# A change to a kernel

A Trainium2 kernel in raw Bass. Each change is traced through the code before it is run; then its result is given, and at the end why.

## The inputs

From the reference program:

~~~python
kernel_name = 'mk_adaln_attn_ffn_d1_seqx_r4_bd2cd5'
~~~

The reference program's inputs, by name, type and shape:

~~~text
x: float32 [16, 256, 256]
itok_B_0_8: int32 [16]
itok_B_0_15: int32 [16]
L0_cond_W1: float32 [10, 256, 64]
L0_cond_b1: float32 [10, 64]
L0_cond_W2: float32 [10, 64, 256]
L0_cond_b2: float32 [10, 256]
L0_cond_gamma: float32 [10, 256]
L0_cond_beta: float32 [10, 256]
L0_attn_segment_pos: int32 [2, 512]
L0_attn_Wq: float32 [256, 256]
L0_attn_Wk: float32 [16, 256]
L0_attn_Wv: float32 [16, 256]
L0_attn_Wf: float32 [256, 256]
L0_attn_bf: float32 [256]
L0_cond2_fc1_w: float32 [1024, 256]
L0_cond2_fc1_b: float32 [1024]
L0_cond2_fc2_w: float32 [192, 1024]
L0_cond2_fc2_b: float32 [192]
L0_cond2_experts_w: float32 [16, 64, 1024]
L0_cond2_experts_b: float32 [16, 64]
L0_ffn_w1_w: float32 [1024, 256]
L0_ffn_w1_s: float32 [1024]
L0_ffn_w2_w: float32 [1024, 256]
L0_ffn_w2_s: float32 [1024]
L0_ffn_h1_w: float32 [1024, 1024]
L0_ffn_h1_s: float32 [1024]
L0_ffn_h2_w: float32 [1024, 1024]
L0_ffn_h2_s: float32 [1024]
L0_ffn_w3_w: float32 [256, 1024]
L0_ffn_w3_s: float32 [256]
~~~

## The kernel

This version passes the check below. Parts that the changes do not touch are left out, as marked.

~~~python
from contextlib import ExitStack
import numpy as np
import concourse.bass as bass
from concourse import mybir
F32 = mybir.dt.float32
F32R = mybir.dt.float32r
BF16 = mybir.dt.bfloat16
I32 = mybir.dt.int32
U32 = mybir.dt.uint32
ALU = mybir.AluOpType
ACT = mybir.ActivationFunctionType
AX = mybir.AxisListType
P = 128
B, T, D = 16, 256, 256
KD = D // P
NT = T // P
TOK = B * T
L, A = 10, 64
NH, HD = 16, 16
NP = NH // 2
SLOT = 64
HID = 1024
KH = HID // P
E, PART = 16, 64
SHARED = D - PART
EPS = 1e-5
QSCALE = HD ** -0.5
HEAD = 1
HEAD_STARTED = "xa_split expert_split y_ready yc_split out_ready unit_mm prod_ready act_ready y_stored c_act out_stored".split()
TW = 512
TILES = TOK // TW
BT = TW // T
W1_AT = 0
W2_AT = W1_AT + KD * HID
H1_AT = W2_AT + KD * HID
H2_AT = H1_AT + KH * HID
W3_AT = H2_AT + KH * HID
FFN_COLS = W3_AT + KH * D
LATE = (2, 5)
C_UNITS = 4 * KH + KD
FILLS = 6
CHECK = FFN_COLS // TILES
def max_fill(f):
    return (0, 4 * f, 4) if f < 2 else (1, 2 * (f - 2), 2)
def score_fill(f):
    if f in LATE:
        return 4 * LATE.index(f), 4, P, P
    return 2 * [0, 1, None, 2, 3][f], 2, 0, 0
def build(nc, x_t, x_tok, lang, expert, cond_w1, cond_w2, cond_vec, w_qv, w_k, w_f, b_f, ident_d, mask_d, sel_d,
          fc1_w, fc1_b, fc2_w, fc2_b, exp_w, exp_b, ffn_d, ffn_s, out_t):
    ctx = ExitStack()
    with ctx:
        def sb(name, shape, dt=F32, where=ctx):
            return where.enter_context(nc.sbuf_tensor(name, shape, dt))
        def sem(name):
            return ctx.enter_context(nc.semaphore(name))
        bank = [ctx.enter_context(nc.psum_tensor(f"bank{i}", [P, 512], F32)) for i in range(4)]
        pair_bank = [ctx.enter_context(nc.psum_tensor(f"pair{i}", [P, 2, 512], F32)) for i in range(2)]
        ring = bank[0:2]
        side = bank[2:4]
        banks = [b[:, :] for b in bank] + [b[:, i, :] for b in pair_bank for i in range(2)]
        ffn_scratch = nc.dram_tensor("ffn_scratch", (P, FFN_COLS), F32).ap()
        x1_scratch = nc.dram_tensor("x1_scratch", (P, KD, TOK), F32).ap()
        y_scratch = nc.dram_tensor("y_scratch", (P, KD, TOK), F32).ap()
        ffn_w = sb("ffn_w", [P, FFN_COLS], F32R)
        fc1_bias = sb("fc1_bias", [P, KH])
        fc2_bias = sb("fc2_bias", [P, 1 + BT])
# ... lines 68 to 71 left out
        SC_W1, SC_W2, SC_H1, SC_H2 = (scales[:, i * KH:(i + 1) * KH] for i in range(4))
        SC_W3 = scales[:, 4 * KH:4 * KH + KD]
# ... lines 74 to 148 left out
        g_raw = sb("g_raw", [P, 2, TW], F32, two)
# ... lines 150 to 157 left out
        yc_hi = sb("yc_hi_b", [P, KD, TW], F32R, three)
        yc_lo = sb("yc_lo_b", [P, KD, TW], F32R, three)
        h_hi = [sb(f"h{i}_hi", [P, KH, TW], F32R, three) for i in range(2)]
        h_lo = [sb(f"h{i}_lo", [P, KH, TW], F32R, three) for i in range(2)]
        sil = sb("sil", [P, 2, TW], F32, three)
        h_raw = sb("h_raw", [P, 2, TW], F32, three)
        resid2 = sb("resid2", [P, KD, TW], F32, three)
        outs = sb("outs", [P, KD, TW], F32, three)
        three.close()
        block = ctx.enter_context(nc.Block())
        def is_first(n):
            return isinstance(n, int) and n == 0
        def is_last(n):
            return isinstance(n, int) and n == B - 1
        def settle(eng, name):
            eng.sem_inc(s[name], 1)
        @block.sync
        def _(sp):
# ... lines 176 to 188 left out
            def load_resid(b):
                if not is_first(b):
                    sp.wait_ge(s["x1_out"], KD * b)
                sp.dma_start(resid[:, :, :], x_t[:, :, bass.ds(b * T, T)]).then_inc(s["resid_loaded"], 16)
            def store_x1(b):
                sp.wait_ge(s["x1_out"], KD * (b + 1))
                sp.dma_start(x1_scratch[:, :, bass.ds(b * T, T)], x1[:, :, :]).then_inc(s["x1_stored"], 16)
# ... lines 196 to 205 left out
            sp.dma_start(fc2_raw, fc2_w).then_inc(s["raw_loaded"], 16)
            sp.dma_start(fc1_bias[:, :], fc1_b).then_inc(s["raw_loaded"], 16)
            sp.dma_start(scales[:, :], ffn_s).then_inc(s["raw_loaded"], 16)
            load_front(1)
            sp.dma_start(ffn_scratch, ffn_d).then_inc(s["ffn_copied"], 16)
            sp.wait_ge(s["ffn_copied"], 16)
            sp.dma_start(ffn_w[:, :].bitcast(F32), ffn_scratch).then_inc(s["ffn_loaded"], 16)
            with sp.Fori(0, B - 2) as b:
                load_front(b + 2)
                store_x1(b)
# ... lines 216 to 221 left out
            def load_expert(t):
                for j in range(BT):
                    e = sp.value_load(expert[0:1, bass.ds(t * BT + j, 1)], min_val=0, max_val=E - 1)
                    sp.dma_start(exp_raw[:, j], exp_w[bass.ds(e, 1)].rearrange("a p k h -> p (a k) h")).then_inc(s["expert_loaded"], 16)
                    sp.dma_start(fc2_bias[SHARED - P:P, 1 + j:2 + j], exp_b[bass.ds(e, 1)].rearrange("a p o -> p (a o)")).then_inc(s["bias_loaded"], 16)
            sp.dma_start(fc2_bias[:, 0:1], fc2_b[0]).then_inc(s["bias_loaded"], 16)
            for j in range(BT):
                sp.dma_start(fc2_bias[0:SHARED - P, 1 + j:2 + j], fc2_b[1, 0:SHARED - P]).then_inc(s["bias_loaded"], 16)
            with sp.Fori(0, TILES) as t:
                sp.wait_ge(s["xa_split"], HEAD + t)
                sp.dma_start(xa[:, :, :], x1_scratch[:, :, bass.ds(t * TW, TW)]).then_inc(s["xa_loaded"], 16)
                sp.wait_ge(s["expert_split"], HEAD + 2 * t)
                settle(sp, "sp_settled")
                sp.wait_ge(s["y_ready"], HEAD + 3 * t)
                settle(sp, "sp_settled")
                load_expert(t)
                sp.wait_ge(s["y_ready"], HEAD + 3 * (t + 1))
                sp.dma_start(y_scratch[:, :, bass.ds(t * TW, TW)], y[:, :, :]).then_inc(s["y_stored"], 16)
            sp.wait_ge(s["y_stored"], HEAD + 16 * TILES)
            sp.wait_ge(s["phase2_over"], 4)
            with sp.Fori(0, TILES) as t:
                sp.wait_ge(s["yc_split"], HEAD + t)
                sp.dma_start(yc[:, :, :], y_scratch[:, :, bass.ds(t * TW, TW)]).then_inc(s["yc_loaded"], 16)
                sp.wait_ge(s["out_ready"], HEAD + KD * t)
                sp.dma_start(resid2[:, :, :], x1_scratch[:, :, bass.ds(t * TW, TW)]).then_inc(s["resid2_loaded"], 16)
                sp.wait_ge(s["out_ready"], HEAD + KD * (t + 1))
                sp.dma_start(out_t[:, :, bass.ds(t * TW, TW)], outs[:, :, :]).then_inc(s["out_stored"], 16)
            sp.wait_ge(s["out_stored"], HEAD + 16 * TILES)
        @block.gpsimd
        def _(pool):
            for name in HEAD_STARTED:
                pool.sem_inc(s[name], HEAD)
            nc.gpsimd.memset(q_parts[:, :, :, :], 0.0).then_inc(s["const_made"], 1)
            nc.gpsimd.memset(m2[:, :, :, :], 0.0).then_inc(s["const_made"], 1)
# ... lines 256 to 264 left out
            def rstd_of(n):
                pool.wait_ge(s["veps_ready"], n + 1)
                if isinstance(n, int) and n == 0:
                    pool.wait_ge(s["const_made"], 6)
                nc.gpsimd.tensor_tensor(rstd[:, :], veps[:, :], half[:, :], ALU.pow).then_inc(s["rstd_ready"], 1)
            def high_again(n, t):
                pool.wait_ge(s["q_hi"], NT * n + t + 1)
                settle(pool, "pool_settled")
                nc.gpsimd.tensor_copy(q_parts[:, t, :, 2 * HD:3 * HD], q_parts[:, t, :, 0:HD]).then_inc(s["q_again"], 1)
            def split_fc():
                pool.wait_ge(s["raw_loaded"], 64)
                nc.gpsimd.tensor_copy(fc1_hi[:, :, :], fc1_raw.rearrange("p (k h) -> p k h", k=KD)).then_inc(s["split_step"], 1)
                nc.gpsimd.tensor_copy(fc2a_hi[:, :, :], fc2_raw[:, :, 0:P]).then_inc(s["split_step"], 1)
                for j in range(BT):
                    nc.gpsimd.tensor_copy(fc2b_hi[:, :, j, 0:SHARED - P], fc2_raw[:, :, P:SHARED]).then_inc(s["split_step"], 1)
                pool.wait_ge(s["split_step"], 2 + BT)
                nc.gpsimd.tensor_tensor(fc1_lo[:, :, :], fc1_raw.rearrange("p (k h) -> p k h", k=KD), fc1_hi[:, :, :].bitcast(F32), ALU.subtract).then_inc(s["fc_split"], 1)
                nc.gpsimd.tensor_tensor(fc2a_lo[:, :, :], fc2_raw[:, :, 0:P], fc2a_hi[:, :, :].bitcast(F32), ALU.subtract).then_inc(s["fc_split"], 1)
                for j in range(BT):
                    nc.gpsimd.tensor_tensor(fc2b_lo[:, :, j, 0:SHARED - P], fc2_raw[:, :, P:SHARED], fc2b_hi[:, :, j, 0:SHARED - P].bitcast(F32), ALU.subtract).then_inc(s["fc_split"], 1)
# ... lines 285 to 300 left out
            def causal(b, f):
                pool.wait_ge(s["exp_done"], FILLS * b + f + 1)
                settle(pool, "pool_settled")
                first = score_fill(f)[0]
                v = p1[:, first // 4] if f in LATE else p0[:, first // 2]
                v = v.rearrange("p a c t -> p (a c) t")[:, :, 0:P]
                nc.gpsimd.affine_select(out=v, in_=v, compare_op=ALU.is_ge, fill=0.0, base=0,
                                        pattern=[[0, v.shape[1]], [1, P]], channel_multiplier=-1).then_inc(s["masked"], 1)
            def back(b, more):
                move(b)
                if more:
                    rstd_of(b + 1)
                    high_again(b + 1, 0)
                for f in range(FILLS):
                    causal(b, f)
                if more:
                    high_again(b + 1, 1)
# ... lines 318 to 320 left out
            back(B - 1, False)
            pool.wait_ge(s["fc_split"], 2 + BT)
            pool.wait_ge(s["masked"], FILLS * B)
            pool.sem_inc(s["phase1_over"], 1)
            pool.wait_ge(s["phase1_over"], 4)
            with pool.Fori(0, TILES) as t:
                pool.wait_ge(s["expert_loaded"], 16 * BT * (t + 1))
                pool.wait_ge(s["unit_mm"], HEAD + (KH + KD) * t)
                settle(pool, "pool_settled")
                for j in range(BT):
                    nc.gpsimd.tensor_copy(fc2b_hi[:, :, j, SHARED - P:P], exp_raw[:, j]).then_inc(s["expert_hi"], 1)
                pool.wait_ge(s["expert_hi"], BT * (t + 1))
                for j in range(BT):
                    nc.gpsimd.tensor_tensor(fc2b_lo[:, :, j, SHARED - P:P], exp_raw[:, j], fc2b_hi[:, :, j, SHARED - P:P].bitcast(F32), ALU.subtract).then_inc(s["expert_split"], 1)
            pool.wait_ge(s["expert_split"], HEAD + BT * TILES)
            pool.sem_inc(s["phase2_over"], 1)
        @block.scalar
        def _(act):
            def hidden(n):
                act.wait_ge(s["hidden_mm"], n + 1)
                nc.scalar.activation(h_t[0:A, :], side[0][0:A, 0:T], ACT.Relu, bias=vec[0:A, 4:5]).then_inc(s["hidden_out"], 1)
            def affine(n):
                act.wait_ge(s["norm_t_mm"], n + 1)
                for k in range(KD):
                    last = nc.scalar.activation(norm_t[:, k, :], side[1][:, k * T:(k + 1) * T], ACT.Identity,
                                                bias=vec[:, 2 + k:3 + k], scale=vec[:, k:k + 1])
                last.then_inc(s["norm_t_out"], 1)
            def queries_out(b, t):
                act.wait_ge(s["q_t_mm"], 4 * b + 2 * t + 1)
                nc.scalar.activation(q_t[:, 0:4, t * P:(t + 1) * P], ring[0][:, :].rearrange("p (c t) -> p c t", c=4),
                                     ACT.Copy).then_inc(s["q_t_act"], 1)
            def exponential(b, f):
                act.wait_ge(s["score_mm"], FILLS * b + f + 1)
                first = score_fill(f)[0]
                dst = p1[:, first // 4] if f in LATE else p0[:, first // 2]
                nc.scalar.activation(dst.rearrange("p a c t -> p a (c t)"), pair_bank[f % 2][:, :, :], ACT.Exp).then_inc(s["exp_done"], 1)
            def attention_out(b):
                act.wait_ge(s["att_t_mm"], b + 1)
                nc.scalar.activation(att_t[:, :, :], side[0][:, :].rearrange("p (k t) -> p k t", k=KD), ACT.Copy).then_inc(s["att_t_out"], 1)
            def back(b, prev, more):
                queries_out(b, 0)
                queries_out(b, 1)
# ... lines 363 to 378 left out
            affine(0)
            act.wait_ge(s["fc_split"], 2 + BT)
            back(0, False, True)
            with act.Fori(1, B - 1) as b:
                back(b, True, True)
            back(B - 1, True, False)
            attention_out(B - 1)
            act.wait_ge(s["att_t_out"], B)
            act.sem_inc(s["phase1_over"], 1)
            act.wait_ge(s["phase1_over"], 4)
            with act.Fori(0, TILES) as t:
                for m in range(KH):
                    act.wait_ge(s["unit_mm"], HEAD + (KH + KD) * t + m + 1)
                    if m >= 2:
                        act.wait_ge(s["act_ready"], HEAD + KH * t + m - 1)
                    else:
                        act.wait_ge(s["act_ready"], HEAD + KH * t)
                    nc.scalar.activation(g_raw[:, m % 2, :], bank[m % 4][:, :], ACT.Gelu, bias=fc1_bias[:, m:m + 1]).then_inc(s["raw_ready"], 1)
            act.wait_ge(s["raw_ready"], KH * TILES)
            act.sem_inc(s["phase2_over"], 1)
            act.wait_ge(s["phase2_over"], 4)
            with act.Fori(0, TILES) as t:
                for m in range(KH):
                    act.wait_ge(s["c_mm"], C_UNITS * t + 2 * m + 1)
                    if m >= 2:
                        act.wait_ge(s["prod_ready"], HEAD + KH * t + m - 1)
                    else:
                        act.wait_ge(s["prod_ready"], HEAD + KH * t)
                    nc.scalar.activation(sil[:, m % 2, :], bank[(2 * m) % 4][:, :], ACT.Silu, scale=SC_W1[:, m:m + 1]).then_inc(s["sil_ready"], 1)
                for layer in range(2):
                    for m in range(KH):
                        g = 2 * KH + layer * KH + m
                        act.wait_ge(s["c_mm"], C_UNITS * t + g + 1)
                        act.wait_ge(s["c_ready"], 3 * KH * t + (1 + layer) * KH + m - 1)
                        sc = (SC_H1, SC_H2)[layer]
                        nc.scalar.activation(h_raw[:, m % 2, :], bank[g % 4][:, :], ACT.Gelu, scale=sc[:, m:m + 1]).then_inc(s["c_act"], 1)
        @block.vector
        def _(dve):
            def add_adapted(n):
                dve.wait_ge(s["adapted_mm"], n + 1)
                nc.vector.tensor_tensor(u[:, :, :], side[1][:, :].rearrange("p (t d) -> p t d", t=NT), xtok[:, :, :], ALU.add).then_inc(s["u_out"], 1)
                dve.wait_ge(s["u_out"], n + 1)
                for t in range(NT):
                    nc.vector.bn_stats(stats[:, t, :], u[:, t, :]).then_inc(s["stats_ready"], 1)
                dve.wait_ge(s["stats_ready"], NT * (n + 1))
                settle(dve, "dve_settled")
                for t in range(NT):
                    nc.vector.bn_aggr(moments[:, t, :], stats[:, t, :]).then_inc(s["moments_ready"], 1)
                dve.wait_ge(s["moments_ready"], NT * (n + 1))
                nc.vector.tensor_scalar(veps[:, :], moments[:, :, 1], EPS, None, ALU.add).then_inc(s["veps_ready"], 1)
            def normalise(n):
                dve.wait_ge(s["rstd_ready"], n + 1)
                for t in range(NT):
                    nc.vector.tensor_scalar(norm[:, t, :], u[:, t, :], moments[:, t, 0:1], rstd[:, t:t + 1],
                                            ALU.subtract, ALU.mult).then_inc(s["norm_ready"], 1)
            def keys_of(n):
                dve.wait_ge(s["keys_mm"], n + 1)
                if not is_first(n):
                    dve.wait_ge(s["keys_moved"], n)
                src = side[0]
                nc.vector.tensor_copy(keys_new[:, :], src[:, 0:T]).then_inc(s["keys_hi"], 1)
                dve.wait_ge(s["keys_hi"], n + 1)
                nc.vector.tensor_tensor(keys_new[32:64, :], src[32:64, 0:T], keys_new[32:64, :].bitcast(F32), ALU.subtract).then_inc(s["keys_low"], 1)
                nc.vector.tensor_tensor(keys_new[96:128, :], src[96:128, 0:T], keys_new[96:128, :].bitcast(F32), ALU.subtract).then_inc(s["keys_out"], 1)
            def queries_of(n, t):
# ... lines 444 to 447 left out
                q = src[:, 0:D].rearrange("p (h c) -> p h c", h=NH)
                nc.vector.tensor_scalar(q_parts[:, t, :, 0:HD].bitcast(F32R), q, QSCALE, None, ALU.mult).then_inc(s["q_hi"], 1)
                dve.wait_ge(s["q_hi"], NT * n + t + 1)
                nc.vector.scalar_tensor_tensor(out=q_parts[:, t, :, HD:2 * HD].bitcast(F32R), in0=q, scalar=QSCALE, in1=q_parts[:, t, :, 0:HD],
                                               op0=ALU.mult, op1=ALU.subtract).then_inc(s["q_low"], 1)
                nc.vector.tensor_copy(values_new[:, t, 0:HD], src[:, D:D + HD]).then_inc(s["qv_out"], 1)
            def queries_out(b, t):
                dve.wait_ge(s["q_t_mm"], 4 * b + 2 * t + 2)
                nc.vector.tensor_copy(q_t[:, 4:8, t * P:(t + 1) * P], ring[1][:, :].rearrange("p (c t) -> p c t", c=4)).then_inc(s["q_t_dve"], 1)
            def maximum(b, f):
                dve.wait_ge(s["max_mm"], FILLS * b + f + 1)
                t, first, pairs = max_fill(f)
                nc.vector.tensor_reduce(neg_max[:, t, first:first + pairs, :].rearrange("p c a -> p a c"),
                                        pair_bank[f % 2][:, :, :].rearrange("p a (c k) -> p a c k", c=pairs),
                                        AX.X, ALU.max, negate=True).then_inc(s["max_out"], 1)
            def split_maxima(b):
                dve.wait_ge(s["max_out"], FILLS * (b + 1))
                nm = neg_max[:, :, :, :].rearrange("p t c a -> p t (c a)")
                for half_ in range(2):
                    nc.vector.tensor_copy(m2[:, :, half_, 0:NH].bitcast(F32R), nm).then_inc(s["m2_hi"], 1)
                dve.wait_ge(s["m2_hi"], 2 * (b + 1))
                for half_ in range(2):
                    nc.vector.tensor_tensor(m2[:, :, half_, NH:2 * NH].bitcast(F32R), nm, m2[:, :, half_, 0:NH], ALU.subtract).then_inc(s["m2_ready"], 1)
            def attention(b, t):
                dve.wait_ge(s["pv_t_mm"], NT * b + t + 1)
                o = side[1 - t][:, :].rearrange("p (h c) -> p h c", h=NH)
                nc.vector.reciprocal(recip[:, t, :], o[:, :, HD]).then_inc(s["recip_done"], 1)
                dve.wait_ge(s["recip_done"], NT * b + t + 1)
                nc.vector.tensor_tensor(att[:, t, :].rearrange("p (h c) -> p h c", h=NH), o[:, :, 0:HD],
                                        recip[:, t, :].rearrange("p (h c) -> p h c", c=1).broadcast_to([P, NH, HD]), ALU.mult).then_inc(s["att_out"], 1)
            def add_residual(b):
                dve.wait_ge(s["resid_loaded"], 16 * (b + 1))
                if not is_first(b):
                    dve.wait_ge(s["x1_stored"], 16 * b)
                for m in range(KD):
                    dve.wait_ge(s["proj_mm"], KD * b + m + 1)
                    nc.vector.scalar_tensor_tensor(out=x1[:, m, :], in0=side[1 - m][:, 0:T], scalar=bf[:, m:m + 1], in1=resid[:, m, :],
                                                   op0=ALU.add, op1=ALU.add).then_inc(s["x1_out"], 1)
            def back(b, prev, more):
                queries_out(b, 0)
                queries_out(b, 1)
# ... lines 489 to 518 left out
            queries_of(0, 1)
            back(0, False, True)
            with dve.Fori(1, B - 1) as b:
                back(b, True, True)
            back(B - 1, True, False)
            attention(B - 1, 0)
            attention(B - 1, 1)
            add_residual(B - 1)
            dve.wait_ge(s["x1_out"], KD * B)
            dve.sem_inc(s["phase1_over"], 1)
            dve.wait_ge(s["phase1_over"], 4)
            nc.vector.memset(bits[:, :], 0.0).then_inc(s["bits_step"], 1)
            dve.wait_ge(s["ffn_loaded"], 16)
            with dve.Fori(0, TILES) as t:
                dve.wait_ge(s["xa_loaded"], 16 * (t + 1))
                dve.wait_ge(s["unit_mm"], HEAD + (KH + KD) * t)
                nc.vector.tensor_copy(xa_hi[:, :, :], xa[:, :, :]).then_inc(s["xa_hi"], 1)
                dve.wait_ge(s["xa_hi"], t + 1)
                nc.vector.tensor_tensor(xa_lo[:, :, :], xa[:, :, :], xa_hi[:, :, :].bitcast(F32), ALU.subtract).then_inc(s["xa_split"], 1)
                for m in range(KH):
                    dve.wait_ge(s["raw_ready"], KH * t + m + 1)
                    nc.vector.tensor_copy(g_hi[:, m, :], g_raw[:, m % 2, :]).then_inc(s["hi_ready"], 1)
                    dve.wait_ge(s["hi_ready"], KH * t + m + 1)
                    nc.vector.tensor_tensor(g_lo[:, m, :], g_raw[:, m % 2, :], g_hi[:, m, :].bitcast(F32), ALU.subtract).then_inc(s["act_ready"], 1)
                dve.wait_ge(s["bits_step"], t + 1)
                nc.vector.tensor_tensor(bits[:, :], bits[:, :], ffn_w[:, bass.ds(t * CHECK, CHECK)].bitcast(U32), ALU.bitwise_or).then_inc(s["bits_step"], 1)
                dve.wait_ge(s["bias_loaded"], 16 * (1 + BT) + 16 * BT * (t + 1))
                dve.wait_ge(s["y_stored"], HEAD + 16 * t)
                dve.wait_ge(s["unit_mm"], HEAD + (KH + KD) * t + KH + 1)
                nc.vector.tensor_scalar(y[:, 0, :], bank[0][:, :], fc2_bias[:, 0:1], None, ALU.add).then_inc(s["y_ready"], 1)
                dve.wait_ge(s["unit_mm"], HEAD + (KH + KD) * t + KH + 2)
                for j in range(BT):
                    nc.vector.tensor_scalar(y[:, 1, j * T:(j + 1) * T], bank[1][:, j * T:(j + 1) * T], fc2_bias[:, 1 + j:2 + j], None, ALU.add).then_inc(s["y_ready"], 1)
            dve.wait_ge(s["bits_step"], TILES + 1)
            nc.vector.tensor_scalar(bits_low[:, :], bits[:, :], 0xFFF, None, ALU.bitwise_and).then_inc(s["bits_step"], 1)
            dve.wait_ge(s["bits_step"], TILES + 2)
            nc.vector.tensor_reduce(bits_top[:, :], bits_low[:, :], AX.X, ALU.max).then_inc(s["bits_step"], 1)
            dve.wait_ge(s["bits_step"], TILES + 3)
            nc.vector.tensor_copy(low_bits[:, :], bits_top[:, :]).then_inc(s["bits_max"], 1)
            dve.wait_ge(s["bits_summed"], 1)
            nc.vector.tensor_copy(low_count[:, :], bank[2][0:1, 0:1]).then_inc(s["flag_ready"], 1)
            dve.wait_ge(s["y_ready"], HEAD + 3 * TILES)
            dve.wait_ge(s["flag_ready"], 1)
            dve.sem_inc(s["phase2_over"], 1)
            dve.wait_ge(s["phase2_over"], 4)
            def split(dst_hi, dst_lo, src, done):
                nc.vector.tensor_copy(dst_hi, src).then_inc(s["c_hi"], 1)
                dve.wait_ge(s["c_hi"], done + 1)
                nc.vector.tensor_tensor(dst_lo, src, dst_hi.bitcast(F32), ALU.subtract).then_inc(s["c_ready"], 1)
            with dve.Fori(0, TILES) as t:
                dve.wait_ge(s["yc_loaded"], 16 * (t + 1))
                nc.vector.tensor_copy(yc_hi[:, :, :], yc[:, :, :]).then_inc(s["yc_hi"], 1)
                dve.wait_ge(s["yc_hi"], t + 1)
                nc.vector.tensor_tensor(yc_lo[:, :, :], yc[:, :, :], yc_hi[:, :, :].bitcast(F32), ALU.subtract).then_inc(s["yc_split"], 1)
                for m in range(KH):
                    dve.wait_ge(s["sil_ready"], KH * t + m + 1)
                    dve.wait_ge(s["c_mm"], C_UNITS * t + 2 * m + 2)
                    dve.wait_ge(s["c_act"], HEAD + 2 * KH * t)
                    nc.vector.scalar_tensor_tensor(out=h_raw[:, m % 2, :], in0=bank[(2 * m + 1) % 4][:, :], scalar=SC_W2[:, m:m + 1],
                                                   in1=sil[:, m % 2, :], op0=ALU.mult, op1=ALU.mult).then_inc(s["prod_ready"], 1)
                    dve.wait_ge(s["prod_ready"], HEAD + KH * t + m + 1)
                    split(h_hi[0][:, m, :], h_lo[0][:, m, :], h_raw[:, m % 2, :], 3 * KH * t + m)
                for layer in range(2):
                    for m in range(KH):
                        dve.wait_ge(s["c_act"], HEAD + 2 * KH * t + layer * KH + m + 1)
                        split(h_hi[1 - layer][:, m, :], h_lo[1 - layer][:, m, :], h_raw[:, m % 2, :], 3 * KH * t + (1 + layer) * KH + m)
                dve.wait_ge(s["resid2_loaded"], 16 * (t + 1))
                dve.wait_ge(s["out_stored"], HEAD + 16 * t)
                for m in range(KD):
                    g = 4 * KH + m
                    dve.wait_ge(s["c_mm"], C_UNITS * t + g + 1)
                    nc.vector.scalar_tensor_tensor(out=outs[:, m, :], in0=bank[g % 4][:, :], scalar=SC_W3[:, m:m + 1], in1=resid2[:, m, :],
                                                   op0=ALU.mult, op1=ALU.add).then_inc(s["out_ready"], 1)
        @block.tensor
        def _(pe):
            mm = nc.tensor.matmul
            def half_rows(par):
                return slice(SLOT * par, SLOT * (par + 1))
            def adapter_in(n):
                pe.wait_ge(s["front_loaded"], 80 * (n + 1))
                if not is_first(n):
                    pe.wait_ge(s["qv_out"], NT * (n - 1) + 1)
                for k in range(KD):
                    last = mm(side[0][0:A, 0:T], w1c[:, k, :], xt[:, k, :], start=k == 0, stop=k == KD - 1)
                last.then_inc(s["hidden_mm"], 1)
            def adapter_out(n, prev):
                pe.wait_ge(s["hidden_out"], n + 1)
                if prev:
                    pe.wait_ge(s["att_out"], NT * (n - 2) + 1)
                elif not is_first(n):
                    pe.wait_ge(s["qv_out"], NT * n)
                for t in range(NT):
                    last = mm(side[1][:, t * D:(t + 1) * D], h_t[:, t * P:(t + 1) * P], w2c[:, :], start=True, stop=True)
                last.then_inc(s["adapted_mm"], 1)
            def norm_transposed(n, prev):
                pe.wait_ge(s["norm_ready"], NT * (n + 1))
                if prev:
                    pe.wait_ge(s["x1_out"], KD * (n - 2) + 1)
                for k in range(KD):
                    for t in range(NT):
                        last = nc.tensor.transpose(side[1][:, k * T + t * P:k * T + (t + 1) * P], norm[:, t, k * P:(k + 1) * P], ident[:, :])
                last.then_inc(s["norm_t_mm"], 1)
            def project_keys(n, prev):
                pe.wait_ge(s["norm_t_out"], n + 1)
                if prev:
                    pe.wait_ge(s["x1_out"], KD * (n - 1))
                for k in range(KD):
                    last = mm(side[0][:, 0:T], wk[:, k, :], norm_t[:, k, :], start=k == 0, stop=k == KD - 1)
                last.then_inc(s["keys_mm"], 1)
            def project_queries(n, t):
                if t == 0:
                    pe.wait_ge(s["keys_out"], n + 1)
                elif not is_first(n):
                    pe.wait_ge(s["max_t_out"], n)
                for k in range(KD):
                    last = mm(side[t][:, 0:D + HD], norm_t[:, k, t * P:(t + 1) * P], wqv[:, k, :], start=k == 0, stop=k == KD - 1)
                last.then_inc(s["qv_mm"], 1)
# ... lines 636 to 646 left out
            def max_scores(b, f):
# ... lines 648 to 665 left out
                last.then_inc(s["max_mm"], 1)
            def maxima_transposed(b, prev, more):
                pe.wait_ge(s["m2_ready"], 2 * (b + 1))
                if not more:
                    pe.wait_ge(s["x1_out"], KD * (b - 1) + 1)
                for t in range(NT):
                    last = nc.tensor.transpose(side[1][:, t * P:(t + 1) * P], m2[:, t, :, :].rearrange("p a c -> p (a c)"), ident[:, :])
                last.then_inc(s["max_t_mm"], 1)
# ... lines 674 to 693 left out
            def products(b, late):
# ... lines 695 to 709 left out
                last.then_inc(s["late_mm" if late else "early_mm"], 1)
            def products_transposed(b, t, more):
                if t == 0:
                    pe.wait_ge(s["early_out"], b + 1)
# ... lines 714 to 725 left out
            def attention_transposed(b):
                pe.wait_ge(s["att_out"], NT * (b + 1))
                for k in range(KD):
                    for t in range(NT):
                        last = nc.tensor.transpose(side[0][:, k * T + t * P:k * T + (t + 1) * P], att[:, t, k * P:(k + 1) * P], ident[:, :])
                last.then_inc(s["att_t_mm"], 1)
            def project_out(b, more):
                pe.wait_ge(s["att_t_out"], b + 1)
                if more:
                    pe.wait_ge(s["u_out"], b + 3)
                for m in range(KD):
                    for k in range(KD):
                        last = mm(side[1 - m][:, 0:T], wf[:, k, m * P:(m + 1) * P], att_t[:, k, :], start=k == 0, stop=k == KD - 1)
                    last.then_inc(s["proj_mm"], 1)
            def back(b, prev, more):
                queries_transposed(b, 0, 0)
                queries_transposed(b, 0, 1)
# ... lines 743 to 773 left out
                if more:
                    project_queries(b + 1, 1)
                products(b, True)
            pe.wait_ge(s["const_loaded"], 96)
            pe.wait_ge(s["const_made"], 6)
            pe.wait_ge(s["sel_made"], 2)
            pe.wait_ge(s["row_made"], 1)
            adapter_in(0)
            adapter_out(0, False)
            norm_transposed(0, False)
            project_keys(0, False)
            project_queries(0, 0)
            project_queries(0, 1)
            back(0, False, True)
            with pe.Fori(1, B - 1) as b:
                back(b, True, True)
            back(B - 1, True, False)
            products_transposed(B - 1, 0, False)
            products_transposed(B - 1, 1, False)
            attention_transposed(B - 1)
            project_out(B - 1, False)
            pe.wait_ge(s["late_mm"], B)
            pe.wait_ge(s["proj_mm"], KD * B)
            pe.sem_inc(s["phase1_over"], 1)
            pe.wait_ge(s["phase1_over"], 4)
            with pe.Fori(0, TILES) as t:
                base = (KH + KD) * t
                pe.wait_ge(s["xa_split"], HEAD + t + 1)
                for m in range(KH):
                    if m >= 4:
                        pe.wait_ge(s["raw_ready"], KH * t + m - 3)
                    elif m < 2:
                        pe.wait_ge(s["y_ready"], HEAD + 3 * t)
                    cols = slice(m * P, (m + 1) * P)
                    passes = [(w, v, k) for w, v in ((fc1_hi, xa_hi), (fc1_hi, xa_lo), (fc1_lo, xa_hi)) for k in range(KD)]
                    for i, (w, v, k) in enumerate(passes):
                        last = mm(bank[m % 4][:, :], w[:, k, cols], v[:, k, :], start=i == 0, stop=i == len(passes) - 1)
                    last.then_inc(s["unit_mm"], 1)
                for k in range(KH):
                    pe.wait_ge(s["act_ready"], HEAD + KH * t + k + 1)
                    if k == 0:
                        pe.wait_ge(s["raw_ready"], KH * t + 6)
                    for i, (w, v) in enumerate(((fc2a_hi, g_hi), (fc2a_hi, g_lo), (fc2a_lo, g_hi))):
                        last = mm(bank[0][:, :], w[:, k, :], v[:, k, :], start=k == 0 and i == 0, stop=k == KH - 1 and i == 2)
                last.then_inc(s["unit_mm"], 1)
                pe.wait_ge(s["expert_split"], HEAD + BT * (t + 1))
                for j in range(BT):
                    for k in range(KH):
                        for i, (w, v) in enumerate(((fc2b_hi, g_hi), (fc2b_hi, g_lo), (fc2b_lo, g_hi))):
                            last = mm(bank[1][:, j * T:(j + 1) * T], w[:, k, j, :], v[:, k, j * T:(j + 1) * T],
                                      start=k == 0 and i == 0, stop=k == KH - 1 and i == 2)
                last.then_inc(s["unit_mm"], 1)
            pe.wait_ge(s["bits_max"], 1)
            mm(bank[2][0:1, 0:1], low_bits[:, :], ones[:, :], start=True, stop=True).then_inc(s["bits_summed"], 1)
            pe.wait_ge(s["flag_ready"], 1)
            pe.sem_inc(s["phase2_over"], 1)
            pe.wait_ge(s["phase2_over"], 4)
            def ffn(dt):
                def w_at(at, k, width, m):
                    w = ffn_w[:, at + k * width + m * P:at + k * width + (m + 1) * P]
                    return w if dt is F32R else w.bitcast(dt)
                def v_at(v, k):
                    return v[:, k, :] if dt is F32R else v[:, k, :].bitcast(dt)
                def unit(t, g, at, width, m, hi, lo, tiles, ready):
                    for k in range(tiles):
                        if ready is not None and m == 0:
                            pe.wait_ge(s["c_ready"], ready + k + 1)
                        for i, v in enumerate((hi, lo)):
                            last = mm(bank[g % 4][:, :], w_at(at, k, width, m), v_at(v, k), start=k == 0 and i == 0, stop=k == tiles - 1 and i == 1)
                    last.then_inc(s["c_mm"], 1)
                with pe.Fori(0, TILES) as t:
                    pe.wait_ge(s["yc_split"], HEAD + t + 1)
                    pe.wait_ge(s["out_ready"], HEAD + KD * t)
                    for m in range(KH):
                        if m >= 2:
                            pe.wait_ge(s["sil_ready"], KH * t + m - 1)
                        unit(t, 2 * m, W1_AT, HID, m, yc_hi, yc_lo, KD, None)
                        if m >= 2:
                            pe.wait_ge(s["prod_ready"], HEAD + KH * t + m - 1)
                        unit(t, 2 * m + 1, W2_AT, HID, m, yc_hi, yc_lo, KD, None)
                    for layer, at in enumerate((H1_AT, H2_AT)):
                        for m in range(KH):
                            if layer == 0 and m < 4:
                                pe.wait_ge(s["prod_ready"], HEAD + KH * t + (7, 7, 8, 8)[m])
                            else:
                                pe.wait_ge(s["c_act"], HEAD + 2 * KH * t + layer * KH + m - 3)
                            unit(t, 2 * KH + layer * KH + m, at, HID, m, h_hi[layer], h_lo[layer], KH, 3 * KH * t + layer * KH)
                    for m in range(KD):
                        pe.wait_ge(s["c_act"], HEAD + 2 * KH * t + 2 * KH + m - 3)
                        unit(t, 4 * KH + m, W3_AT, D, m, h_hi[0], h_lo[0], KH, 3 * KH * t + 2 * KH)
            with pe.register("low_bits_found") as found:
                nc.tensor.reg_load(found, low_count[0:1, 0:1])
                with pe.If_ne(found, 0):
                    ffn(F32)
                with pe.Else():
                    ffn(F32R)
def tiles(a):
    a = np.ascontiguousarray(a)
    return np.ascontiguousarray(a.reshape(-1, P, a.shape[-1]).transpose(1, 0, 2))
def kernel(**inputs):
    import ml_dtypes
    import concourse.bacc as _bacc
    from concourse.bass_utils import run_bass_kernel_spmd as _run
    g = {k: np.asarray(v) for k, v in inputs.items()}
    z = np.zeros
    x = g["x"]
    a = {}
    a["x_t"] = tiles(x.reshape(TOK, D).T)
    a["x_tok"] = x.reshape(B, NT, P, D).transpose(0, 2, 1, 3)
    a["lang"] = g["itok_B_0_8"].reshape(1, B)
    a["expert"] = g["itok_B_0_15"].reshape(1, B)
    a["cond_w1"] = g["L0_cond_W1"].reshape(L, KD, P, A).transpose(0, 2, 1, 3)
    a["cond_w2"] = np.concatenate([g["L0_cond_W2"], g["L0_cond_b2"][:, None, :]], 1)
    vec = z((L, P, 5), np.float32)
    vec[:, :, 0:2] = g["L0_cond_gamma"].reshape(L, KD, P).transpose(0, 2, 1)
# ... lines 889 to 893 left out
    for at in (0, 16, 32, 64, 80, 96):
# ... lines 895 to 917 left out
    for name, v in a.items():
        v = np.ascontiguousarray(v)
        arrays[f"in_{name}"] = v
        args[name] = nc.dram_tensor(f"in_{name}", v.shape, mybir.dt.from_np(v.dtype), kind="ExternalInput").ap()
    out_t = nc.dram_tensor("out_t", (P, KD, TOK), F32, kind="ExternalOutput").ap()
# ... lines 923 to 927 left out
~~~

## The check

Each version is built for the chip and then run in the instruction-level simulator with its race detector on. The run must end, and the outputs must be finite and agree with the reference within bounds. A version can fail by a data race, a semaphore race, a deadlock, NaN or inf, wrong values, a read of memory that it has not written, or a refusal by the build. The simulator fills memory that was never written with NaN and refuses most reads of bytes that still belong to an earlier tile. The race detector takes semaphore waits and drains, with what follows from them, as order. Queue order serves between TensorE's matmuls and transposes, except in the row-tile case below; on another engine it does not order a compute instruction's write after an earlier compute instruction's read, whatever the distance. It also counts as data races, when nothing orders them, two engines on one PSUM bank and 32-partition quadrant, reads included; two matmuls from different row tiles of one tiling mode into one bank and quadrant; and two Pool instructions in which different Q7 cores both read or both write the same 16 partitions, the cores being counted from each operand's start partition. A wait on an engine's compute instruction covers its earlier compute instructions. Most reads of SBUF or PSUM bytes last written under another tensor's name are refused, padding included.

## Change 1, to the kernel above

~~~diff
--- before.py
+++ after.py
@@ -393,7 +393,7 @@
                         act.wait_ge(s["act_ready"], HEAD + KH * t + m - 1)
                     else:
                         act.wait_ge(s["act_ready"], HEAD + KH * t)
-                    nc.scalar.activation(g_raw[:, m % 2, :], bank[m % 4][:, :], ACT.Gelu, bias=fc1_bias[:, m:m + 1]).then_inc(s["raw_ready"], 1)
+                    nc.scalar.activation(g_raw[:, m % 2, :], banks[m % 6], ACT.Gelu, bias=fc1_bias[:, m:m + 1]).then_inc(s["raw_ready"], 1)
             act.wait_ge(s["raw_ready"], KH * TILES)
             act.sem_inc(s["phase2_over"], 1)
             act.wait_ge(s["phase2_over"], 4)
@@ -404,14 +404,14 @@
                         act.wait_ge(s["prod_ready"], HEAD + KH * t + m - 1)
                     else:
                         act.wait_ge(s["prod_ready"], HEAD + KH * t)
-                    nc.scalar.activation(sil[:, m % 2, :], bank[(2 * m) % 4][:, :], ACT.Silu, scale=SC_W1[:, m:m + 1]).then_inc(s["sil_ready"], 1)
+                    nc.scalar.activation(sil[:, m % 2, :], banks[(2 * m) % 8], ACT.Silu, scale=SC_W1[:, m:m + 1]).then_inc(s["sil_ready"], 1)
                 for layer in range(2):
                     for m in range(KH):
                         g = 2 * KH + layer * KH + m
                         act.wait_ge(s["c_mm"], C_UNITS * t + g + 1)
                         act.wait_ge(s["c_ready"], 3 * KH * t + (1 + layer) * KH + m - 1)
                         sc = (SC_H1, SC_H2)[layer]
-                        nc.scalar.activation(h_raw[:, m % 2, :], bank[g % 4][:, :], ACT.Gelu, scale=sc[:, m:m + 1]).then_inc(s["c_act"], 1)
+                        nc.scalar.activation(h_raw[:, m % 2, :], banks[g % 8], ACT.Gelu, scale=sc[:, m:m + 1]).then_inc(s["c_act"], 1)
         @block.vector
         def _(dve):
             def add_adapted(n):
@@ -529,26 +529,35 @@
             dve.wait_ge(s["phase1_over"], 4)
             nc.vector.memset(bits[:, :], 0.0).then_inc(s["bits_step"], 1)
             dve.wait_ge(s["ffn_loaded"], 16)
-            with dve.Fori(0, TILES) as t:
+            def split_x(t):
                 dve.wait_ge(s["xa_loaded"], 16 * (t + 1))
-                dve.wait_ge(s["unit_mm"], HEAD + (KH + KD) * t)
+                if not is_first(t):
+                    dve.wait_ge(s["unit_mm"], HEAD + (KH + KD) * (t - 1) + KH)
                 nc.vector.tensor_copy(xa_hi[:, :, :], xa[:, :, :]).then_inc(s["xa_hi"], 1)
                 dve.wait_ge(s["xa_hi"], t + 1)
                 nc.vector.tensor_tensor(xa_lo[:, :, :], xa[:, :, :], xa_hi[:, :, :].bitcast(F32), ALU.subtract).then_inc(s["xa_split"], 1)
+            def cond2_tile(t, more):
                 for m in range(KH):
                     dve.wait_ge(s["raw_ready"], KH * t + m + 1)
                     nc.vector.tensor_copy(g_hi[:, m, :], g_raw[:, m % 2, :]).then_inc(s["hi_ready"], 1)
                     dve.wait_ge(s["hi_ready"], KH * t + m + 1)
                     nc.vector.tensor_tensor(g_lo[:, m, :], g_raw[:, m % 2, :], g_hi[:, m, :].bitcast(F32), ALU.subtract).then_inc(s["act_ready"], 1)
+                if more:
+                    split_x(t + 1)
                 dve.wait_ge(s["bits_step"], t + 1)
                 nc.vector.tensor_tensor(bits[:, :], bits[:, :], ffn_w[:, bass.ds(t * CHECK, CHECK)].bitcast(U32), ALU.bitwise_or).then_inc(s["bits_step"], 1)
                 dve.wait_ge(s["bias_loaded"], 16 * (1 + BT) + 16 * BT * (t + 1))
-                dve.wait_ge(s["y_stored"], HEAD + 16 * t)
+                if not is_first(t):
+                    dve.wait_ge(s["y_stored"], HEAD + 16 * t)
                 dve.wait_ge(s["unit_mm"], HEAD + (KH + KD) * t + KH + 1)
-                nc.vector.tensor_scalar(y[:, 0, :], bank[0][:, :], fc2_bias[:, 0:1], None, ALU.add).then_inc(s["y_ready"], 1)
+                nc.vector.tensor_scalar(y[:, 0, :], banks[6], fc2_bias[:, 0:1], None, ALU.add).then_inc(s["y_ready"], 1)
                 dve.wait_ge(s["unit_mm"], HEAD + (KH + KD) * t + KH + 2)
                 for j in range(BT):
-                    nc.vector.tensor_scalar(y[:, 1, j * T:(j + 1) * T], bank[1][:, j * T:(j + 1) * T], fc2_bias[:, 1 + j:2 + j], None, ALU.add).then_inc(s["y_ready"], 1)
+                    nc.vector.tensor_scalar(y[:, 1, j * T:(j + 1) * T], banks[7][:, j * T:(j + 1) * T], fc2_bias[:, 1 + j:2 + j], None, ALU.add).then_inc(s["y_ready"], 1)
+            split_x(0)
+            with dve.Fori(0, TILES - 1) as t:
+                cond2_tile(t, True)
+            cond2_tile(TILES - 1, False)
             dve.wait_ge(s["bits_step"], TILES + 1)
             nc.vector.tensor_scalar(bits_low[:, :], bits[:, :], 0xFFF, None, ALU.bitwise_and).then_inc(s["bits_step"], 1)
             dve.wait_ge(s["bits_step"], TILES + 2)
@@ -565,16 +574,20 @@
                 nc.vector.tensor_copy(dst_hi, src).then_inc(s["c_hi"], 1)
                 dve.wait_ge(s["c_hi"], done + 1)
                 nc.vector.tensor_tensor(dst_lo, src, dst_hi.bitcast(F32), ALU.subtract).then_inc(s["c_ready"], 1)
-            with dve.Fori(0, TILES) as t:
+            def split_y(t):
                 dve.wait_ge(s["yc_loaded"], 16 * (t + 1))
+                if not is_first(t):
+                    dve.wait_ge(s["c_mm"], C_UNITS * (t - 1) + 2 * KH)
                 nc.vector.tensor_copy(yc_hi[:, :, :], yc[:, :, :]).then_inc(s["yc_hi"], 1)
                 dve.wait_ge(s["yc_hi"], t + 1)
                 nc.vector.tensor_tensor(yc_lo[:, :, :], yc[:, :, :], yc_hi[:, :, :].bitcast(F32), ALU.subtract).then_inc(s["yc_split"], 1)
+            def ffn_tile(t, more):
                 for m in range(KH):
                     dve.wait_ge(s["sil_ready"], KH * t + m + 1)
                     dve.wait_ge(s["c_mm"], C_UNITS * t + 2 * m + 2)
-                    dve.wait_ge(s["c_act"], HEAD + 2 * KH * t)
-                    nc.vector.scalar_tensor_tensor(out=h_raw[:, m % 2, :], in0=bank[(2 * m + 1) % 4][:, :], scalar=SC_W2[:, m:m + 1],
+                    if m < 2 and not is_first(t):
+                        dve.wait_ge(s["c_ready"], 3 * KH * t)
+                    nc.vector.scalar_tensor_tensor(out=h_raw[:, m % 2, :], in0=banks[(2 * m + 1) % 8], scalar=SC_W2[:, m:m + 1],
                                                    in1=sil[:, m % 2, :], op0=ALU.mult, op1=ALU.mult).then_inc(s["prod_ready"], 1)
                     dve.wait_ge(s["prod_ready"], HEAD + KH * t + m + 1)
                     split(h_hi[0][:, m, :], h_lo[0][:, m, :], h_raw[:, m % 2, :], 3 * KH * t + m)
@@ -582,13 +595,19 @@
                     for m in range(KH):
                         dve.wait_ge(s["c_act"], HEAD + 2 * KH * t + layer * KH + m + 1)
                         split(h_hi[1 - layer][:, m, :], h_lo[1 - layer][:, m, :], h_raw[:, m % 2, :], 3 * KH * t + (1 + layer) * KH + m)
+                    if layer == 0 and more:
+                        split_y(t + 1)
                 dve.wait_ge(s["resid2_loaded"], 16 * (t + 1))
-                dve.wait_ge(s["out_stored"], HEAD + 16 * t)
+                if not is_first(t):
+                    dve.wait_ge(s["out_stored"], HEAD + 16 * t)
                 for m in range(KD):
-                    g = 4 * KH + m
-                    dve.wait_ge(s["c_mm"], C_UNITS * t + g + 1)
-                    nc.vector.scalar_tensor_tensor(out=outs[:, m, :], in0=bank[g % 4][:, :], scalar=SC_W3[:, m:m + 1], in1=resid2[:, m, :],
+                    dve.wait_ge(s["c_mm"], C_UNITS * t + 4 * KH + m + 1)
+                    nc.vector.scalar_tensor_tensor(out=outs[:, m, :], in0=banks[6 + m], scalar=SC_W3[:, m:m + 1], in1=resid2[:, m, :],
                                                    op0=ALU.mult, op1=ALU.add).then_inc(s["out_ready"], 1)
+            split_y(0)
+            with dve.Fori(0, TILES - 1) as t:
+                ffn_tile(t, True)
+            ffn_tile(TILES - 1, False)
         @block.tensor
         def _(pe):
             mm = nc.tensor.matmul
@@ -797,30 +816,26 @@
             pe.sem_inc(s["phase1_over"], 1)
             pe.wait_ge(s["phase1_over"], 4)
             with pe.Fori(0, TILES) as t:
-                base = (KH + KD) * t
                 pe.wait_ge(s["xa_split"], HEAD + t + 1)
                 for m in range(KH):
-                    if m >= 4:
-                        pe.wait_ge(s["raw_ready"], KH * t + m - 3)
-                    elif m < 2:
-                        pe.wait_ge(s["y_ready"], HEAD + 3 * t)
+                    if m >= 6:
+                        pe.wait_ge(s["raw_ready"], KH * t + m - 5)
                     cols = slice(m * P, (m + 1) * P)
                     passes = [(w, v, k) for w, v in ((fc1_hi, xa_hi), (fc1_hi, xa_lo), (fc1_lo, xa_hi)) for k in range(KD)]
                     for i, (w, v, k) in enumerate(passes):
-                        last = mm(bank[m % 4][:, :], w[:, k, cols], v[:, k, :], start=i == 0, stop=i == len(passes) - 1)
+                        last = mm(banks[m % 6], w[:, k, cols], v[:, k, :], start=i == 0, stop=i == len(passes) - 1)
                     last.then_inc(s["unit_mm"], 1)
+                pe.wait_ge(s["y_ready"], HEAD + (1 + BT) * t)
                 for k in range(KH):
                     pe.wait_ge(s["act_ready"], HEAD + KH * t + k + 1)
-                    if k == 0:
-                        pe.wait_ge(s["raw_ready"], KH * t + 6)
                     for i, (w, v) in enumerate(((fc2a_hi, g_hi), (fc2a_hi, g_lo), (fc2a_lo, g_hi))):
-                        last = mm(bank[0][:, :], w[:, k, :], v[:, k, :], start=k == 0 and i == 0, stop=k == KH - 1 and i == 2)
+                        last = mm(banks[6], w[:, k, :], v[:, k, :], start=k == 0 and i == 0, stop=k == KH - 1 and i == 2)
                 last.then_inc(s["unit_mm"], 1)
                 pe.wait_ge(s["expert_split"], HEAD + BT * (t + 1))
                 for j in range(BT):
                     for k in range(KH):
                         for i, (w, v) in enumerate(((fc2b_hi, g_hi), (fc2b_hi, g_lo), (fc2b_lo, g_hi))):
-                            last = mm(bank[1][:, j * T:(j + 1) * T], w[:, k, j, :], v[:, k, j * T:(j + 1) * T],
+                            last = mm(banks[7][:, j * T:(j + 1) * T], w[:, k, j, :], v[:, k, j * T:(j + 1) * T],
                                       start=k == 0 and i == 0, stop=k == KH - 1 and i == 2)
                 last.then_inc(s["unit_mm"], 1)
             pe.wait_ge(s["bits_max"], 1)
@@ -834,33 +849,34 @@
                     return w if dt is F32R else w.bitcast(dt)
                 def v_at(v, k):
                     return v[:, k, :] if dt is F32R else v[:, k, :].bitcast(dt)
-                def unit(t, g, at, width, m, hi, lo, tiles, ready):
+                def unit(t, bank, at, width, m, hi, lo, tiles, ready):
                     for k in range(tiles):
                         if ready is not None and m == 0:
                             pe.wait_ge(s["c_ready"], ready + k + 1)
                         for i, v in enumerate((hi, lo)):
-                            last = mm(bank[g % 4][:, :], w_at(at, k, width, m), v_at(v, k), start=k == 0 and i == 0, stop=k == tiles - 1 and i == 1)
+                            last = mm(bank, w_at(at, k, width, m), v_at(v, k), start=k == 0 and i == 0, stop=k == tiles - 1 and i == 1)
                     last.then_inc(s["c_mm"], 1)
                 with pe.Fori(0, TILES) as t:
                     pe.wait_ge(s["yc_split"], HEAD + t + 1)
-                    pe.wait_ge(s["out_ready"], HEAD + KD * t)
                     for m in range(KH):
-                        if m >= 2:
-                            pe.wait_ge(s["sil_ready"], KH * t + m - 1)
-                        unit(t, 2 * m, W1_AT, HID, m, yc_hi, yc_lo, KD, None)
-                        if m >= 2:
-                            pe.wait_ge(s["prod_ready"], HEAD + KH * t + m - 1)
-                        unit(t, 2 * m + 1, W2_AT, HID, m, yc_hi, yc_lo, KD, None)
+                        if m >= 4:
+                            pe.wait_ge(s["sil_ready"], KH * t + m - 3)
+                        elif m == 3:
+                            pe.wait_ge(s["out_ready"], HEAD + KD * t)
+                        unit(t, banks[(2 * m) % 8], W1_AT, HID, m, yc_hi, yc_lo, KD, None)
+                        if m >= 4:
+                            pe.wait_ge(s["prod_ready"], HEAD + KH * t + m - 3)
+                        unit(t, banks[(2 * m + 1) % 8], W2_AT, HID, m, yc_hi, yc_lo, KD, None)
                     for layer, at in enumerate((H1_AT, H2_AT)):
                         for m in range(KH):
-                            if layer == 0 and m < 4:
-                                pe.wait_ge(s["prod_ready"], HEAD + KH * t + (7, 7, 8, 8)[m])
+                            if layer == 0:
+                                pe.wait_ge(s["prod_ready"], HEAD + KH * t + 5 + m // 2)
                             else:
-                                pe.wait_ge(s["c_act"], HEAD + 2 * KH * t + layer * KH + m - 3)
-                            unit(t, 2 * KH + layer * KH + m, at, HID, m, h_hi[layer], h_lo[layer], KH, 3 * KH * t + layer * KH)
+                                pe.wait_ge(s["c_act"], HEAD + 2 * KH * t + m + 1)
+                            unit(t, banks[m], at, HID, m, h_hi[layer], h_lo[layer], KH, 3 * KH * t + layer * KH)
                     for m in range(KD):
-                        pe.wait_ge(s["c_act"], HEAD + 2 * KH * t + 2 * KH + m - 3)
-                        unit(t, 4 * KH + m, W3_AT, D, m, h_hi[0], h_lo[0], KH, 3 * KH * t + 2 * KH)
+                        pe.wait_ge(s["c_act"], HEAD + 2 * KH * t + KH + 6 + m + 1)
+                        unit(t, banks[6 + m], W3_AT, D, m, h_hi[0], h_lo[0], KH, 3 * KH * t + 2 * KH)
             with pe.register("low_bits_found") as found:
                 nc.tensor.reg_load(found, low_count[0:1, 0:1])
                 with pe.If_ne(found, 0):
~~~

### Trace

1. The diff, hunk by hunk.
 - Scalar, phase 2: the Gelu source goes from `bank[m % 4]` to `banks[m % 6]`.
 - Scalar, phase 3: the Silu source becomes `banks[(2 * m) % 8]` and the Gelu source `banks[g % 8]`.
 - Vector, phase 2: the loop is cut into `split_x(t)` and `cond2_tile(t, more)`. `split_x(t + 1)` now stands between the g splits and the y adds of tile t. It touches xa, xa_hi, xa_lo, `xa_loaded`, `unit_mm`, `xa_split`. The y adds read banks[6] and banks[7].
 - Vector, phase 3: `split_y` and `ffn_tile`, with `split_y(t + 1)` after layer 0. The `c_act` wait becomes a `c_ready` wait, and outs is fed from `banks[6 + m]`.
 - TensorE, phase 2: fc1 over six banks, fc2a in banks[6], fc2b in banks[7], with moved waits.
 - TensorE, phase 3: eight banks, with new `sil_ready`, `prod_ready` and `c_act` thresholds and the `out_ready` wait moved.
 - The sync and gpsimd blocks have no hunk.

2. Constants and operands. TOK = 4096, TILES = 8, BT = 2, KH = 8, KD = 2, C_UNITS = 34, HEAD = 1. `banks` is bank0..3, then pair0[0], pair0[1], pair1[0], pair1[1]: eight views of 512 fp32, one 2 KiB bank each. Each matmul output stays within one bank, and only ScalarE and VectorE read them, which the Trainium skill's PSUM page allows. `is_first` returns False for a loop variable, so its guards emit the wait inside the loops.

3. Phase 2, fc1 banks. Does TensorE overwrite a bank before Gelu has read it? Unit 6 goes to bank 0 and waits `raw_ready >= 8t + 1`; unit 7 goes to bank 1 and waits 8t + 2. Units 0 to 5 of tile t+1 follow TensorE's own `act_ready >= HEAD + 8t + k + 1` up to k = 7. Each `act_ready` follows a `raw_ready`, so all eight Gelu reads of tile t are over. At t = 0, `phase1_over` covers it.

4. Phase 2, fc2 banks. banks[6] and banks[7] are read by the y adds, three `y_ready` per tile. TensorE has `pe.wait_ge(s["y_ready"], HEAD + (1 + BT) * t)`, which is 1 + 3t, before fc2a. That line protects both.

5. xa_hi and xa_lo reuse. `split_x(t + 1)` waits `unit_mm >= HEAD + 10t + 8`, that is, all eight fc1 units of tile t. The count matches ten increments per tile, so the write comes after the reads.

6. xa itself. Who loads tile t+1 of xa, and when? The sync queue's loop for trip t is, in order:
 - `sp.wait_ge(s["xa_split"], HEAD + t)`, then the xa DMA of tile t, `xa_loaded` += 16;
 - `expert_split >= HEAD + 2t`, `y_ready >= HEAD + 3t`, `load_expert(t)`;
 - `sp.wait_ge(s["y_ready"], HEAD + 3 * (t + 1))`, then the store of y.
 So the DMA for tile t+1 is issued only in trip t+1, behind the wait for y of tile t.

7. Trip 0 by hand.
 - Sync: `xa_split` = 1 meets 1; xa tile 0 is loaded and `xa_loaded` = 16. `expert_split` = 1 and `y_ready` = 1 pass; experts are loaded. Then it waits for `y_ready >= 4`.
 - Vector: `split_x(0)` waits for 16 and passes; `xa_split` = 2. `cond2_tile(0, True)` splits eight g units, and `act_ready` reaches 9. Then `split_x(1)` executes `dve.wait_ge(s["xa_loaded"], 16 * (t + 1))` with argument 1, needing 32.
 - `xa_loaded` is 16. The next 16 come from the sync trip 1, which sits behind `y_ready >= 4`.
 - After Pool's start increment of HEAD, `y_ready` is incremented only in the y adds of `cond2_tile`, which come after `split_x(t + 1)` on the vector queue. It stays at 1.
 Vector waits on sync and sync waits on vector: a cycle, independent of timing.

8. Could another engine release it? TensorE runs the eight fc1 units, fc2a (y_ready >= 1 holds) and fc2b (`expert_split >= 3` holds after the Pool splits), bringing `unit_mm` to 11. In its trip 1 it waits `xa_split >= 3`, which is at 2. Scalar waits `unit_mm >= 12`. Pool waits `expert_loaded >= 64`, and only sync's `load_expert(1)` would raise it. None increments `xa_loaded`. Some sync lines are left out (176 to 188, 196 to 205, 216 to 221). The printed loop loads every tile from 0 to 7 itself, and the old loop's counts 16(t + 1) fit just that, so the verdict needs nothing from the unseen lines.

9. Is there a race before the stall? Until then vector runs the split of tile 0 behind `phase1_over` and `xa_loaded`. The g_raw halves are guarded by `act_ready >= HEAD + m - 1`: g_raw[0] is rewritten at m = 2 after one split is complete. The first write of g_hi needs no guard in tile 0 beyond `phase1_over`. Gelu reads bank 1 while TensorE writes bank 2, which are different banks. Nothing unordered shows.

10. Phase 3 for the same shape. `split_y(t + 1)` needs `yc_loaded >= 16(t + 2)` before the outs adds of tile t. Sync's loop issues yc of tile t+1 only after `out_ready >= HEAD + KD * (t + 1)`, which those adds raise. The same cycle would stand here, later in the run.

11. Phase 3 bank thresholds. Pair m >= 4 reuses the banks of pair m - 4, with `sil_ready` and `prod_ready` counts m - 3. H1 unit m reuses the bank of pair 4 + m // 2, whose count is 5 + m // 2. H2 unit m waits `c_act` m + 1. W3 waits KH + 7 + m for banks[6 + m]. The next tile's banks 0 to 5 follow `c_act` 16t + 16, and banks 6 and 7 at m = 3 follow `out_ready >= HEAD + 2(t + 1)`. These agree with their readers.

12. h_raw in phase 3. The product at m < 2 waits `c_ready >= 24t`, and each of those increments follows both the `c_act` write and its reading split. That ordering is sound.

13. Weighing. The bank rotation is consistent. The early input splits were moved ahead of the output adds without moving the sync queue's loads, so phase 2 should stop in tile 0 on every schedule: vector at `xa_loaded >= 32`, sync at `y_ready >= 4`. The phase 3 cycle would not be reached. The forecast is a deadlock.

Verdict before the run: it deadlocks (chance of passing: 3 in 100).

### Result

The version deadlocked.

~~~text
DeadlockException: Deadlock detected!
simulate(): machine quiescent with 40 timeline(s) still parked — deadlock:
  core 0 I-2430: parked on SemWait { wait: SyncWait { sync_type: semaphore, id: 165, ant_name: Some("xa_split"), wait_mode: sem_ge_reg, wait_value: None, wait_reg: Some("PE_tmp_2427") }, receive_overhead_ns: 29 }
  core 0 I-2447: parke
~~~

## Trying a fix

Step 7 found it, and step 10 its phase 3 twin. The printed timeline, I-2430, is TensorE's `xa_split` wait (register `PE_tmp_2427`), which step 8 places in trip 1 at 3; the cut message shows no other complete entry. Sync must load `xa` and `yc` one tile ahead.

~~~diff
--- before.py
+++ after.py
@@ -228,7 +228,8 @@
             for j in range(BT):
                 sp.dma_start(fc2_bias[0:SHARED - P, 1 + j:2 + j], fc2_b[1, 0:SHARED - P]).then_inc(s["bias_loaded"], 16)
-            with sp.Fori(0, TILES) as t:
+            def load_xa(t):
                 sp.wait_ge(s["xa_split"], HEAD + t)
                 sp.dma_start(xa[:, :, :], x1_scratch[:, :, bass.ds(t * TW, TW)]).then_inc(s["xa_loaded"], 16)
+            def cond2_io(t, more):
                 sp.wait_ge(s["expert_split"], HEAD + 2 * t)
                 settle(sp, "sp_settled")
@@ -236,15 +237,28 @@
                 settle(sp, "sp_settled")
                 load_expert(t)
+                if more:
+                    load_xa(t + 1)
                 sp.wait_ge(s["y_ready"], HEAD + 3 * (t + 1))
                 sp.dma_start(y_scratch[:, :, bass.ds(t * TW, TW)], y[:, :, :]).then_inc(s["y_stored"], 16)
+            load_xa(0)
+            with sp.Fori(0, TILES - 1) as t:
+                cond2_io(t, True)
+            cond2_io(TILES - 1, False)
             sp.wait_ge(s["y_stored"], HEAD + 16 * TILES)
             sp.wait_ge(s["phase2_over"], 4)
-            with sp.Fori(0, TILES) as t:
+            def load_yc(t):
                 sp.wait_ge(s["yc_split"], HEAD + t)
                 sp.dma_start(yc[:, :, :], y_scratch[:, :, bass.ds(t * TW, TW)]).then_inc(s["yc_loaded"], 16)
+            def ffn_io(t, more):
                 sp.wait_ge(s["out_ready"], HEAD + KD * t)
                 sp.dma_start(resid2[:, :, :], x1_scratch[:, :, bass.ds(t * TW, TW)]).then_inc(s["resid2_loaded"], 16)
+                if more:
+                    load_yc(t + 1)
                 sp.wait_ge(s["out_ready"], HEAD + KD * (t + 1))
                 sp.dma_start(out_t[:, :, bass.ds(t * TW, TW)], outs[:, :, :]).then_inc(s["out_stored"], 16)
+            load_yc(0)
+            with sp.Fori(0, TILES - 1) as t:
+                ffn_io(t, True)
+            ffn_io(TILES - 1, False)
             sp.wait_ge(s["out_stored"], HEAD + 16 * TILES)
         @block.gpsimd
~~~

Sync now issues `xa` of tile t+1 before waiting for y of tile t, and `yc` likewise before the outs wait. Each load waits for the split of tile t, so the buffer has been read, and each semaphore still gets eight loads. The peeled tile calls `load_expert` with a plain integer, which should build. A bank race hidden by the early stall remains possible, though the recounted thresholds agree, so a pass is likely. Chance of passing: 85 in 100.

The patched version passed the check.

The pass confirms that loading `xa` and `yc` one tile ahead removes the cycle; the patched version was not run on a chip. It cures the fault and takes back no line of the change. The patch was never run without the `yc` hunk, so the pass does not show that it was needed; step 10's count does.

## Why change 1 failed

The vector and sync queues each run in order, and each waits for what the other holds behind its own wait. The cycle stands in the code, and no timing escapes it.

Before the change the same sync loop was safe, because vector waited for the next tile's `xa_loaded` only after its y adds, and for the next `yc_loaded` only after its outs adds.

A chip would hang too: the Trainium skill's page on debugging hangs names an unsatisfiable set of semaphore waits as a cause.

The trace in hindsight. The forecast was right. Step 7 decided it, on the ordering read in step 6; its counts of 16 against 32 and 1 against 4 hold, and step 8's TensorE wait for 3 at 2 fits the semaphore in the message.

Step 12 is false in its reason: "each of those increments follows both the `c_act` write and its reading split". Of the 24 `c_ready` increments per tile, 8 follow products counted by `prod_ready`; the other 16 follow `c_act`. The ordering it draws still stands.

Step 10's phase 3 cycle was not run. The patched version lacks it, since `load_yc(t + 1)` precedes the second `out_ready` wait. Step 8 set the left-out sync lines aside openly.

To carry over. When a consumer's wait for the next tile's load is moved ahead of its output for the current tile, check on the loading queue that this load is issued before that queue waits for the same output. Walk the first trip of both queues with semaphore values.
